# A change to a kernel

A Trainium2 kernel in Tile. Each change is traced through the code before it is run; then its result is given, and at the end why.

## The inputs

From the reference program:

~~~python
kernel_name = 'mk_decoder_preln_d2_seqx_r4_78df49'
~~~

The reference program's inputs, by name, type and shape:

~~~text
x: float32 [8, 256, 512]
ctx_2048: float32 [8, 256, 512]
mask_BxS2_ik0: int32 [8, 256]
L0_attn_w_qkv: float32 [1536, 512]
L0_attn_w_out: float32 [512, 512]
L0_attn_w_c1: float32 [128, 512]
L0_attn_w_c2: float32 [1, 128]
L0_xattn_Wq: float32 [512, 512]
L0_xattn_bq: float32 [512]
L0_xattn_Wk: float32 [512, 512]
L0_xattn_bk: float32 [512]
L0_xattn_Wv: float32 [512, 512]
L0_xattn_bv: float32 [512]
L0_xattn_Wo: float32 [512, 512]
L0_xattn_bo: float32 [512]
L0_xattn_ln_gamma: float32 [512]
L0_xattn_ln_beta: float32 [512]
L0_xattn_residual_scale: float32 []
L0_ffn_gate_weight: float32 [64, 512]
L0_ffn_Wg: float32 [64, 352, 512]
L0_ffn_Wu: float32 [64, 352, 512]
L0_ffn_Wd: float32 [64, 512, 352]
L0_ffn_Sg: float32 [704, 512]
L0_ffn_Su: float32 [704, 512]
L0_ffn_Sd: float32 [512, 704]
L1_attn_in_proj_w: float32 [1284, 512]
L1_attn_conv_w: float32 [768, 4]
L1_attn_conv_b: float32 [768]
L1_attn_dt_bias: float32 [4]
L1_attn_A_log: float32 [4]
L1_attn_D: float32 [4]
L1_attn_norm_w: float32 [512]
L1_attn_out_proj_w: float32 [512, 512]
L1_xattn_gamma: float32 []
L1_ffn_Wr: float32 [512, 8]
L1_ffn_br: float32 [8]
L1_ffn_W1: float32 [512, 2048]
L1_ffn_b1: float32 [2048]
L1_ffn_W2: float32 [2048, 512]
L1_ffn_b2: float32 [512]
L1_ffn_A1: float32 [8, 16, 512]
L1_ffn_B1: float32 [8, 2048, 16]
L1_ffn_A2: float32 [8, 16, 2048]
L1_ffn_B2: float32 [8, 512, 16]
~~~

## The kernel

This version passes the check below. Parts that the changes do not touch are left out, as marked.

~~~python
from contextlib import ExitStack
import numpy as np
import concourse.bass as bass
from concourse import mybir
F32 = mybir.dt.float32
I32 = mybir.dt.int32
U32 = mybir.dt.uint32
U8 = mybir.dt.uint8
BF16 = mybir.dt.bfloat16
AF = mybir.ActivationFunctionType
ALU = mybir.AluOpType
AX = mybir.AxisListType
PSUM = bass.MemoryType.PSUM
DRAM = bass.MemoryType.DRAM
P = 128
B, S, D = 8, 256, 512
T = B * S
NT = T // P
HC = D // P
LN_EPS = 1e-5
HD = 32
SCALE = HD**-0.5
NEG = -1e30
E0, M0, CAP, TOPK, NG, TG = 64, 352, 192, 6, 8, 3
MS, MB = 704, 118
EXPERT_BLOCKS = ((0, 128), (128, 112), (240, 112))
NSLOT = E0 * CAP
NSC = NSLOT // P
BAD = 16384
NH1, NST = 4, 128
E1, F1, R1 = 8, 2048, 16
LORA = 2.0
CONST_W = {
    "ident": P, "lt": P, "gt": P, "le": P, "ones": P,
    "third": HC, "iota": E0, "base": E0,
# ... lines 36 to 47 stand in the diff
        out[name] = (at, at + w)
        at += w
    return out
class Decoder:
    def __init__(self, ctx, tc, a, out):
# ... lines 53 to 55 left out
        self.wpool = ctx.enter_context(tc.tile_pool(name="w", bufs=8))
        self.dram = ctx.enter_context(tc.tile_pool(name="dram", bufs=1, space=DRAM))
    def pool(self, name, bufs=2):
        return self.tc.tile_pool(name=name, bufs=bufs, reuse_waits="tile")
    def psum(self, name):
        return self.tc.tile_pool(name=name, bufs=1, space=PSUM, reuse_waits="tile")
    def bank(self, tag):
        return self.ps.tile([P, 512], F32, tag=tag, name=tag, bufs=4 if tag == "sc" else 2)
    def weight(self, src, n, w, rows=P):
        t = self.wpool.tile([P, 2048], F32, tag="w", name="w")
        v = t[:rows, : n * w].rearrange("p (n w) -> p n w", n=n)
        self.nc.sync.dma_start(v, src)
        return v
    def pin(self, ins):
        return self.tc.keep_in_program_order(ins)
    def mm(self, out, lhs, rhs, start=True, stop=True):
        self.pin(self.nc.tensor.matmul(out, lhs, rhs, start=start, stop=stop))
# ... lines 73 to 76 left out
        for name, (lo, hi) in offsets(CONST_W).items():
# ... lines 78 to 85 left out
        self.col = {k: c[:, lo:hi] for k, (lo, hi) in offsets(COL_W).items()}
        c = self.cpool.tile([P, sum(ROW_W.values())], F32, name="c_rows")
        nc.sync.dma_start(c, a["rows"].partition_broadcast(P))
        self.row = {k: c[:, lo:hi] for k, (lo, hi) in offsets(ROW_W).items()}
        c = self.cpool.tile([P, sum(SMALL_W.values())], F32, name="c_small")
        nc.sync.dma_start(c, a["small"])
        self.small = {k: c[:, lo:hi] for k, (lo, hi) in offsets(SMALL_W).items()}
        self.nhalf = self.cpool.tile([P, 16], F32, name="c_nhalf")
        nc.vector.memset(self.nhalf, -0.5)
    def stage_constants(self, pool, name, widths):
        c = pool.tile([P, sum(widths.values())], F32, name=name)
        self.nc.sync.dma_start(c, self.a[name])
        return {k: c[:, lo:hi] for k, (lo, hi) in offsets(widths).items()}
# ... lines 99 to 106 left out
    def layernorm(self, pool, src, dst=None):
# ... lines 108 to 114 left out
            dst = pool.tile([P, D], F32, tag="xn", name="xn", bufs=3)
        nc.vector.tensor_scalar(dst, src, mv[:, 0:1], r, ALU.subtract, ALU.mult)
        return dst
    def transpose(self, src, dst, n=HC):
        nc = self.nc
        t = self.bank("pt")
        for c in range(n):
            nc.tensor.transpose(t[:, c * P : (c + 1) * P], src[:, c * P : (c + 1) * P], self.ident)
        nc.any.tensor_copy(dst, t[:, : n * P].rearrange("p (c t) -> p c t", c=n))
# ... lines 124 to 137 stand in the diff
        return got
    def diag(self, pool, r, n, tag="dg"):
# ... lines 140 to 147 left out
    def l0_attention(self):
        nc, a = self.nc, self.a
        LEAD = 10
        W = 3 * P // 2
# ... lines 152 to 159 left out
        with ExitStack() as ctx:
# ... lines 161 to 163 left out
            bank = lambda: ps.tile([P, D], F32, tag="mm", name="mm", bufs=2)
# ... lines 165 to 178 left out
            def normal(b):
                made[b]["xn"] = [self.layernorm(pool, self.x[2 * b + i]) for i in range(2)]
            def turn(b):
                xnT = pool.tile([P, HC, S], F32, tag="xnT", name="xnT")
                for i, xn in enumerate(made[b]["xn"]):
                    t = bank()
                    for c in range(HC):
                        blk = slice(c * P, (c + 1) * P)
                        self.pin(nc.tensor.transpose(t[:, blk], xn[:, blk], self.ident))
                    nc.scalar.copy(xnT[:, :, i * P : (i + 1) * P], t.rearrange("p (c t) -> p c t", c=HC))
                made[b]["xnT"] = xnT
# ... lines 190 to 208 left out
            def values(b, i):
                t = bank()
                product([(t, made[b]["xnT"][:, c, i * P : (i + 1) * P], wv[:, c, :]) for c in range(HC)])
                v = made[b][f"v{i}"] = pool.tile([P, D], F32, tag=f"v{i}", name=f"v{i}", bufs=3)
                nc.scalar.copy(v, t)
# ... lines 214 to 261 left out
                parts = pool.tile([P, 2, P], BF16, tag="parts", name="parts")
# ... lines 263 to 274 left out
                t = ps.tile([P, 2 * D], BF16, tag="mm", name="mt", bufs=2)
                for i in range(2):
                    self.pin(nc.tensor.transpose(t[:, i * P : (i + 1) * P], made[b]["parts"][:, i, :], identb))
                mT = made[b]["mT"] = pool.tile([P, S], BF16, tag="mT", name="mT")
# ... lines 279 to 302 left out
            def divide(b, o):
                w = made[b]
                t = bank()
                for h in range(2):
                    g = 2 * o + h
                    self.mm(t[:, half(h)], spread[:, g * P : (g + 1) * P], w["r"])
                nc.vector.tensor_tensor(w[f"o{o}"], w[f"o{o}"], t, ALU.mult)
            def result(b, i):
                w = made[b]
                t = bank()
                product([
                    (t, w[f"o{c // 2}"][:, c % 2 * S + i * P : c % 2 * S + (i + 1) * P], wo[:, c, :])
                    for c in range(HC)
                ])
                x = self.x[2 * b + i]
                nc.vector.tensor_tensor(x, x, t, ALU.add)
# ... lines 319 to 328 left out
            for n in range(-16, 8 * B + 18):
                if n >= -LEAD:
                    step(n)
                for lag, which in ((2, "acc"), (3, "sums")):
                    p = n - lag
                    if p >= 0 and p < 8 * B and p % 2 == 1:
                        outputs(p // 8, p % 8 // 2, which)
# ... lines 336 to 342 stand in the diff
        )
        LO, HI = float(np.exp(np.float32(-50.0))), float(np.exp(np.float32(50.0)))
        head = lambda j: slice(j * HD, (j + 1) * HD)
        half = lambda h: slice(h * S, (h + 1) * S)
        with ExitStack() as ctx:
            one = ctx.enter_context(self.pool("b0c", 1))
            pool = ctx.enter_context(self.pool("b0"))
            ps = ctx.enter_context(self.psum("b0p"))
            bank = lambda: ps.tile([P, D], F32, tag="mm", name="mm", bufs=2)
# ... lines 352 to 355 left out
            upper = one.tile([P, 2 * B], F32, name="upper")
            nc.vector.tensor_copy(upper, mi)
            nc.vector.tensor_scalar(upper, upper, 0.5, HI, ALU.is_gt, ALU.mult)
            nc.vector.tensor_scalar(upper, upper, LO, None, ALU.max)
# ... lines 360 to 379 stand in the diff
                xnT = pool.tile([P, HC, S], F32, tag="xnT", name="xnT", bufs=1)
                for i, xn in enumerate(made[b]["xn"]):
                    t = bank()
                    for c in range(HC):
                        blk = slice(c * P, (c + 1) * P)
                        self.pin(nc.tensor.transpose(t[:, blk], xn[:, blk], self.ident))
                    nc.scalar.copy(xnT[:, :, i * P : (i + 1) * P], t.rearrange("p (c t) -> p c t", c=HC))
                made[b]["xnT"] = xnT
# ... lines 388 to 394 stand in the diff
                        src = [made[b]["xnT"][:, c, :] for c in range(HC)]
                    else:
                        src = [made[b]["ct"][c // 2][:, half(c % 2)] for c in range(HC)]
                    product([(t[:, half(h)], w[:, c, n * P : (n + 1) * P], src[c]) for c in range(HC)])
# ... lines 399 to 404 left out
            def values(b, i):
                t = bank()
                ct = made[b]["ct"]
                product([
# ... lines 409 to 415 stand in the diff
                g, kc = divmod(s, 2)
                w, o = made[b], g % 2 * S
                q, k = w[f"q{g // 2}"], w[f"k{g // 2}"]
                if kc == 0:
                    w["st"] = ps.tile([P, 4, 2, S], F32, tag="st", name="st")
# ... lines 421 to 427 stand in the diff
                nc.vector.scalar_tensor_tensor(e, e, 1.0, low, ALU.max, ALU.mult)
                nc.vector.tensor_scalar(e, e, upper[:, 2 * b + kc : 2 * b + kc + 1], None, ALU.min)
                w[s] = e
            def outputs(b, s):
# ... lines 432 to 438 left out
                for j in range(4):
                    h = slice((4 * g + j) * HD, (4 * g + j + 1) * HD)
                    self.mm(w["acc"][head(j), half(g % 2)], w[f"v{kc}"][:, h], e[:, j, :], kc == 0, kc == 1)
# ... lines 442 to 451 stand in the diff
            def divide(b, o):
                w = made[b]
                t = bank()
                for h in range(2):
                    g = 2 * o + h
                    self.mm(t[:, half(h)], spread[:, g * P : (g + 1) * P], w["r"])
                nc.vector.tensor_tensor(w[f"o{o}"], w[f"o{o}"], t, ALU.mult)
            def result(b, i):
                w = made[b]
                t = bank()
                product([
# ... lines 463 to 469 stand in the diff
                nc.scalar.activation(d, d, AF.Copy, scale=res, accum_out=mu)
                nc.vector.tensor_scalar(mu, mu, -1.0 / D, None, ALU.mult)
                nc.scalar.activation(d, d, AF.Identity, bias=mu)
# ... lines 473 to 477 left out
                nc.gpsimd.tensor_tensor(d, d, self.row["ln_g"], ALU.mult)
                nc.gpsimd.tensor_tensor(d, d, self.row["ln_b"], ALU.add)
                x = self.x[2 * b + i]
                nc.gpsimd.tensor_tensor(x, x, d, ALU.add)
            context(0)
            normal(0)
# ... lines 484 to 569 stand in the diff
                for k in range(TOPK):
                    y = pool.tile([P, D], F32, tag="ye", name="ye", bufs=6)
                    nc.gpsimd.indirect_dma_start(
                        y, None, y_d, bass.IndirectOffsetOnAxis(ap=read[:, k, i : i + 1], axis=0)
                    )
                    nc.vector.scalar_tensor_tensor(
# ... lines 576 to 581 stand in the diff
        nc.vector.tensor_reduce(m, logits, AX.X, ALU.max, negate=True)
        e = pool.tile([P, n], F32, tag=tag + "x", name=tag + "x")
        s = pool.tile([P, 1], F32, tag=tag + "s", name=tag + "s")
        nc.scalar.activation(e, logits, AF.Exp, bias=m, accum_out=s)
        r = pool.tile([P, 1], F32, tag=tag + "r", name=tag + "r")
# ... lines 587 to 700 stand in the diff
        def gather(pair, n):
            w = state.setdefault(pair, {})
            if n == 0:
                w["xgT"] = pool.tile([P, HC, 2 * CAP], F32, tag="xgT", name="xgT")
# ... lines 705 to 710 left out
        def turn(pair, n):
            w = state[pair]
            t = self.bank("pt")
            for c in range(HC):
                blk = slice(c * P, (c + 1) * P)
                self.pin(nc.tensor.transpose(t[:, blk], w[n][:, blk], self.ident))
            nc.any.tensor_copy(w["xgT"][:, :, n * P : (n + 1) * P], t.rearrange("p (c t) -> p c t", c=HC))
# ... lines 718 to 767 left out
        late = []
# ... lines 769 to 784 left out
        for work in late:
# ... lines 786 to 792 left out
        wdt = self.small["wdt"].rearrange("p (c h) -> p c h", c=HC)
        heads = lambda t: t.rearrange("p (h n) -> p h n", h=NH1)
        wide = [P, NH1, P]
# ... lines 796 to 801 left out
            bank = lambda tag: ps.tile([P, D], F32, tag=tag, name=tag, bufs=4 if tag == "sc" else 2)
# ... lines 803 to 808 left out
            def normal(b):
                made[b]["xn"] = [self.layernorm(pool, self.x[2 * b + i]) for i in range(2)]
            def turn(b):
                xnT = made[b]["xnT"] = pool.tile([P, HC, S], F32, tag="xnT", name="xnT")
                for i, xn in enumerate(made[b]["xn"]):
                    t = bank("pt")
                    for c in range(HC):
                        blk = slice(c * P, (c + 1) * P)
                        self.pin(nc.tensor.transpose(t[:, blk], xn[:, blk], self.ident))
                    nc.scalar.copy(xnT[:, :, i * P : (i + 1) * P], t.rearrange("p (c t) -> p c t", c=HC))
# ... lines 819 to 877 left out
                mT = pool.tile(wide, F32, tag="mT", name="mT")
# ... lines 879 to 885 left out
                nc.gpsimd.tensor_tensor(y, each(xb[:, 0, :]), across(self.row["D"]), ALU.mult)
# ... lines 887 to 932 left out
                nc.vector.tensor_tensor(yT, heads(t), across(self.col["norm_w"]), ALU.mult)
            def result(b, i):
                yT = made[b]["yT", i]
                t = bank("mm")
                product([(t, yT[:, c, :], wo[:, c, :]) for c in range(HC)])
                x = self.x[2 * b + i]
                nc.vector.tensor_tensor(x, x, t, ALU.add)
# ... lines 940 to 953 left out
        bias = self.row["dt_bias"].unsqueeze(1).to_broadcast([P, 2, NH1])
        nc.vector.tensor_tensor(v, ps.rearrange("p (i h) -> p i h", i=2), bias, ALU.add)
        nc.vector.scalar_tensor_tensor(u, v, -1.0, v, ALU.mult, ALU.max)
        nc.scalar.activation(u, u, AF.Exp, scale=-1.0)
# ... lines 958 to 968 left out
    def l1_cross(self):
        nc, a = self.nc, self.a
        LEAD = 12
# ... lines 972 to 1005 left out
                parts = pool.tile([P, HC, P], BF16, tag="parts", name="parts")
# ... lines 1007 to 1016 left out
            def turn(u):
                t = ps.tile([P, 2 * D], BF16, tag="s", name="mt", bufs=3)
                for c in range(HC):
                    self.pin(nc.tensor.transpose(t[:, c * P : (c + 1) * P], unit[u]["parts"][:, c, :], identb))
                mT = pool.tile([P, D], BF16, tag="mT", name="mT")
                nc.scalar.copy(mT, t[:, :D])
                unit[u]["mT"] = mT
# ... lines 1024 to 1095 left out
    def l1_ffn(self):
        nc, a = self.nc, self.a
        NF = F1 // P
        G = 2 * P
        w1 = [self.weight(a["W1"][c * P : (c + 1) * P, :].unsqueeze(1), 1, F1) for c in range(HC)]
        w2 = [
# ... lines 1102 to 1108 stand in the diff
            b1 = one.tile([P, F1], F32, name="b1l")
# ... lines 1110 to 1115 stand in the diff
                wts = [pool.tile([P, G], F32, tag=f"wts{k}", name=f"wts{k}") for k in range(2)]
                wsum = pool.tile([P, 2], F32, tag="wsum", name="wsum")
                for i in range(2):
                    xn = self.layernorm(pool, self.x[2 * g + i])
                    tok = slice(i * P, (i + 1) * P)
# ... lines 1121 to 1135 left out
                    base = pool.tile([P, G], F32, tag="base", name="base")
# ... lines 1137 to 1148 left out
                t2 = []
# ... lines 1150 to 1153 left out
                nc.vector.tensor_tensor(t2[0], t2[0], t2[1], ALU.add)
                for i in range(2):
                    tok = slice(i * P, (i + 1) * P)
# ... lines 1157 to 1166 stand in the diff
    def l1_route(self, pool, xnT, hot, wts, wsum, tok):
        nc = self.nc
        wr = self.small["wr"].rearrange("p (c e) -> p c e", c=HC)
        ps = self.bank("mm")
        self.project(ps[:, :E1], lambda c: xnT[:, c, :], lambda c: wr[:, c, :])
        lg = pool.tile([P, E1], F32, tag="lg", name="lg")
        nc.vector.tensor_tensor(lg, ps[:, :E1], self.row["br"], ALU.add)
        probs = self.softmax(pool, lg, E1, "r1")
        top = pool.tile([P, 8], F32, tag="top", name="top")
        nc.vector.max(top, probs)
        ti = pool.tile([P, 8], U32, tag="ti", name="ti")
# ... lines 1178 to 1194 left out
def decode(tc, a, out):
    with ExitStack() as ctx:
        d = Decoder(ctx, tc, a, out)
# ... lines 1198 to 1206 stand in the diff
            d.l1_ffn()
def shape_constants():
    i = np.arange(P)
# ... lines 1210 to 1217 left out
    row = lambda v: np.broadcast_to(v, (P, len(v)))
    parts = {
        "ident": p == f, "lt": p < f, "gt": p > f, "le": p <= f, "ones": np.ones((P, P)),
        "third": np.where(p % HD // 3 == np.arange(HC)[None, :], -1.0, 0.0),
        "iota": row(np.arange(E0)), "base": row(np.arange(E0) * CAP),
        "mask": mask, "keep": keep,
        "cos": np.cos(ang), "sin": np.where(p % 2 == 0, -1.0, 1.0) * np.sin(ang),
# ... lines 1225 to 1229 left out
def layouts(i):
    c = np.ascontiguousarray
    along = lambda v, w=1: v.reshape(-1, P, w).transpose(1, 0, 2).reshape(P, -1)
    feats = lambda w: w.reshape(HC, P, -1).transpose(1, 0, 2).reshape(P, -1)
    flat = lambda v: np.reshape(v, (1, -1))
    ctx = i["ctx_2048"].reshape(T, D)
    proj = i["L1_attn_in_proj_w"].T
    cols = {
# ... lines 1238 to 1255 stand in the diff
        **shape_constants(),
# ... lines 1257 to 1262 stand in the diff
        "Sg": c(i["L0_ffn_Sg"].T), "Su": c(i["L0_ffn_Su"].T), "Sd": c(i["L0_ffn_Sd"].T),
        "Wg": up(i["L0_ffn_Wg"]), "Wu": up(i["L0_ffn_Wu"]), "Wd": c(i["L0_ffn_Wd"].transpose(0, 2, 1)),
        "Wz": c(proj[:, :512]), "Wxbc": c(proj[:, 512:1280]), "wout1": c(i["L1_attn_out_proj_w"].T),
# ... lines 1266 to 1284 left out
~~~

## The check

Each version is built for the chip and then run in the instruction-level simulator with its race detector on. The run must end, and the outputs must be finite and agree with the reference within bounds. A version can fail by a data race, a semaphore race, a deadlock, NaN or inf, wrong values, a read of memory that it has not written, or a refusal by the build. The simulator fills memory that was never written with NaN and refuses most reads of bytes that still belong to an earlier tile. Tile gives a tile its slot at its first write; tiles of one tag take their slots in the order in which the code first writes them, while other ready work may be reordered; a deadlock over slots is found when the kernel is built.

## Change 1, to the kernel above

~~~diff
--- before.py
+++ after.py
@@ -36,12 +36,13 @@
 }
 STAGE0_W = {"mask": 320, "keep": 320, "cos": S, "sin": S}
 NORM_W = {"sel": 56, "spread": HC * P}
-COL_W = {"bq": 4, "bk": 4, "conv_b": 6, "conv_w": 24, "norm_w": 4, "b1": 16}
+COL_W = {"bq": 4, "bk": 4, "conv_b": 6, "conv_w": 24, "norm_w": 4, "b1": 16, "end": 1}
 ROW_W = {
-    "bv": D, "bo": D, "ln_g": D, "ln_b": D, "b2": D, "br": E1,
+    "bv": D, "bo": D, "ln_g": D, "ln_b": D, "br": E1,
     "dt_bias": NH1, "A_log": NH1, "D": NH1, "res": 1, "gamma": 1,
 }
-SMALL_W = {"gate": HC * E0, "wr": HC * E1, "wdt": HC * NH1, "a1": HC * P, "b2l": D}
+SMALL_W = {"gate": HC * E0, "wr": HC * E1, "wdt": HC * NH1}
+FFN_W = {"a1": HC * P, "b2l": D}
 def offsets(widths):
     at, out = 0, {}
     for name, w in widths.items():
@@ -124,14 +125,14 @@
     def project(self, out, lhs, rhs, n=HC):
         for c in range(n):
             self.nc.tensor.matmul(out, lhs(c), rhs(c), start=c == 0, stop=c == n - 1)
-    def nan_clean(self, pool, src, tag, late=False):
+    def nan_clean(self, pool, src, tag, late=False, bufs=2):
         nc = self.nc
         shape = list(src.shape)
         fin = pool.tile(shape, U8, tag="fin", name="fin")
         nc.vector.tensor_scalar(fin, src, 0.0, 0.0, ALU.mult, ALU.is_equal)
-        pos = pool.tile(shape, F32, tag="pos", name="pos")
+        pos = pool.tile(shape, F32, tag="pos", name="pos", bufs=1)
         nc.gpsimd.tensor_scalar(pos, src, 0.0, 1e4, ALU.max, ALU.min)
-        got = pool.tile(shape, F32, tag=tag, name=tag)
+        got = pool.tile(shape, F32, tag=tag, name=tag, bufs=bufs)
         nc.vector.tensor_scalar(got, src, 0.0, -1e4, ALU.min, ALU.max)
         (nc.gpsimd if late else nc.vector).tensor_tensor(got, got, pos, ALU.add)
         nc.vector.copy_predicated(got, fin, src)
@@ -336,7 +337,7 @@
                 for d, work in between[n % 8]:
                     if 0 <= n // 8 + d < B:
                         work(n // 8 + d)
-    def l0_cross(self):
+    def l0_cross(self, front):
         nc, a = self.nc, self.a
         wq, wk, wv, wo = (
             self.weight(a[n].rearrange("(c p) o -> p c o", p=P), HC, D) for n in ("Wq", "Wk", "Wv", "Wo")
@@ -360,20 +361,21 @@
             at = self.stage_constants(one, "norm", NORM_W)
             sel, spread = at["sel"], at["spread"]
             made = {b: {} for b in range(B)}
+            moe = front(one, pool, bank)
             def product(terms):
                 for n, (out, lhs, rhs) in enumerate(terms):
                     self.mm(out, lhs, rhs, start=n == 0, stop=n == len(terms) - 1)
             def context(b):
                 made[b]["ct"] = []
                 for c in range(HC // 2):
-                    t = pool.tile([P, 2 * S], F32, tag="raw", name="raw", bufs=3)
+                    t = pool.tile([P, 2 * S], F32, tag="raw", name="raw")
                     nc.sync.dma_start(
                         t.rearrange("p (c t) -> p c t", c=2),
                         a["ctxT"][2 * c * P : 2 * (c + 1) * P, half(b)].rearrange("(c p) t -> p c t", p=P),
                     )
-                    made[b]["ct"].append(self.nan_clean(pool, t, f"ct{c}", True))
+                    made[b]["ct"].append(self.nan_clean(pool, t, f"ct{c}", True, 1))
             def normal(b):
-                made[b]["xn"] = [pool.tile([P, D], F32, tag="xn", name="xn") for _ in range(2)]
+                made[b]["xn"] = [pool.tile([P, D], F32, tag="xn", name="xn", bufs=3) for _ in range(2)]
                 for i, xn in enumerate(made[b]["xn"]):
                     self.layernorm(pool, self.x[2 * b + i], xn)
             def turn(b):
@@ -388,7 +390,7 @@
             def features(b, name, o):
                 w, bias = (wq, "bq") if name == "q" else (wk, "bk")
                 t = bank()
-                raw = pool.tile([P, 2 * S], F32, tag="raw", name="raw", bufs=3)
+                raw = pool.tile([P, 2 * S], F32, tag="raw", name="raw")
                 for h in range(2):
                     n = 2 * o + h
                     if name == "q":
@@ -409,7 +411,7 @@
                     (t, ct[c // 2][:, c % 2 * S + i * P : c % 2 * S + (i + 1) * P], wv[:, c, :])
                     for c in range(HC)
                 ])
-                raw = pool.tile([P, D], F32, tag="raw", name="raw", bufs=3)
+                raw = pool.tile([P, D], F32, tag="raw", name="raw")
                 nc.vector.tensor_tensor(raw, t, self.row["bv"], ALU.add)
                 made[b][f"v{i}"] = self.nan_clean(pool, raw, f"v{i}", True)
             def scores(b, s):
@@ -421,7 +423,7 @@
                 st = w["st"]
                 for j in range(4):
                     self.mm(st[:, j, kc, :], k[head(j), o + kc * P : o + (kc + 1) * P], q[head(j), o : o + S])
-                e = pool.tile([P, 4, S], F32, tag="e", name="e", bufs=4)
+                e = pool.tile([P, 4, S], F32, tag="e", name="e", bufs=3)
                 nc.scalar.activation(e, st[:, :, kc, :], AF.Exp, scale=SCALE)
                 low = pool.tile([P, 4, S], F32, tag="low", name="low", bufs=1)
                 nc.vector.tensor_scalar(low, e, 1.0, LO, ALU.min, ALU.max)
@@ -442,10 +444,10 @@
                 for j in range(4):
                     self.mm(w["sums"][head(j), :], sel[:, 24 - 8 * g : 56 - 8 * g], e[:, j, :], s == 0, s == 7)
                 if s % 4 == 3:
-                    w[f"o{g // 2}"] = o = pool.tile([P, D], F32, tag=f"o{g // 2}", name=f"o{g // 2}")
+                    w[f"o{g // 2}"] = o = pool.tile([P, D], F32, tag=f"o{g // 2}", name=f"o{g // 2}", bufs=2 - g // 2)
                     nc.scalar.copy(o, w["acc"])
                 if s == 7:
-                    w["r"] = r = pool.tile([P, S], F32, tag="r", name="r")
+                    w["r"] = r = pool.tile([P, S], F32, tag="r", name="r", bufs=1)
                     nc.scalar.copy(r, w["sums"])
                     nc.vector.scalar_tensor_tensor(r, r, 1e-8, r, ALU.mult, ALU.add)
                     nc.vector.reciprocal(r, r)
@@ -463,7 +465,7 @@
                     (t, w[f"o{c // 2}"][:, c % 2 * S + i * P : c % 2 * S + (i + 1) * P], wo[:, c, :])
                     for c in range(HC)
                 ])
-                raw = pool.tile([P, D], F32, tag="raw", name="raw", bufs=3)
+                raw = pool.tile([P, D], F32, tag="raw", name="raw")
                 nc.vector.tensor_tensor(raw, t, self.row["bo"], ALU.add)
                 d = self.nan_clean(pool, raw, "d")
                 mu = pool.tile([P, 1], F32, tag="mu", name="mu")
@@ -484,86 +486,46 @@
             features(0, "k", 0)
             features(0, "k", 1)
             turn(0)
-            context(1)
             for o in range(2):
                 features(0, "q", o)
             for i in range(2):
                 values(0, i)
-            coming = (
-                lambda b: features(b, "k", 0), lambda b: features(b, "k", 1), lambda b: values(b, 0),
-                lambda b: (values(b, 1), turn(b)), lambda b: features(b, "q", 0),
-                lambda b: features(b, "q", 1), None, None,
+            context(1)
+            between = (
+                [(1, lambda b: features(b, "k", 0)), (-3, lambda b: moe["down"](b, 0)), (-2, moe["normal"])],
+                [(1, lambda b: features(b, "k", 1)), (-3, lambda b: moe["down"](b, 1)), (-2, moe["turn"])],
+                [(1, lambda b: values(b, 0)), (-2, moe["route"]), (-2, lambda b: moe["hidden"](b, 0))],
+                [(1, lambda b: values(b, 1)), (1, turn), (-2, lambda b: moe["hidden"](b, 1))],
+                [(-1, lambda b: divide(b, 0)), (1, lambda b: features(b, "q", 0)), (-2, lambda b: moe["hidden"](b, 2))],
+                [(-1, lambda b: divide(b, 1)), (1, lambda b: features(b, "q", 1)), (2, context), (-2, lambda b: moe["hidden"](b, 3))],
+                [(-2, lambda b: moe["hidden"](b, 4)), (-1, lambda b: result(b, 0)), (-2, moe["slots"])],
+                [(-2, lambda b: moe["hidden"](b, 5)), (-1, lambda b: result(b, 1))],
             )
-            for b in range(B + 1):
+            for b in range(B + 3):
                 for s in range(8):
                     if b < B:
                         scores(b, s)
                         if s == 1 and b + 1 < B:
                             normal(b + 1)
-                    if s >= 3 and b < B:
-                        outputs(b, s - 3)
-                    elif s < 3 and b > 0:
-                        outputs(b - 1, s + 5)
-                    if b == B and s > 2:
-                        break
-                    if s in (4, 5) and b > 0:
-                        divide(b - 1, s - 4)
-                    if b + 1 < B and coming[s]:
-                        coming[s](b + 1)
-                    if s == 5 and b + 2 < B:
-                        context(b + 2)
-                    if s > 5 and 0 < b < B:
-                        result(b - 1, s - 6)
-            for o in range(2):
-                divide(B - 1, o)
-            for i in range(2):
-                result(B - 1, i)
+                    p = 8 * b + s - 2
+                    if 0 <= p < 8 * B:
+                        outputs(*divmod(p, 8))
+                    for d, work in between[s]:
+                        if 0 <= b + d < B:
+                            work(b + d)
+                            if work is moe["slots"] and b + d == B - 1:
+                                moe["last"]()
     def l0_moe(self, outer):
         nc, a = self.nc, self.a
         xn_d = self.dram.tile([T, D], F32, name="xn_d")
-        maps = [self.dram.tile([NSLOT, 1], I32, name=f"map{k}_d") for k in range(2)]
         y_d = self.dram.tile([NSLOT, D], F32, name="y_d")
-        sg, su = [], []
-        for src, got in ((a["Sg"], sg), (a["Su"], su)):
-            for c in range(2):
-                got.append(self.weight(src[2 * c * P : 2 * (c + 1) * P, :].rearrange("(c p) m -> p c m", p=P), 2, MS))
-        sd = [
-            self.weight(a["Sd"][: 4 * MB, :].rearrange("(c p) o -> p c o", p=MB), 4, D, rows=MB),
-            self.weight(a["Sd"][4 * MB : 5 * MB, :].unsqueeze(1), 1, D, rows=MB),
-            self.weight(a["Sd"][5 * MB :, :].unsqueeze(1), 1, D, rows=MS - 5 * MB),
-        ]
         keep = outer.enter_context(self.pool("c0k", 1))
         topw = keep.tile([P, NT, 8], F32, name="topw")
         read = keep.tile([P, TOPK, NT], I32, name="read")
         slots = keep.tile([P, NSC], I32, name="slots")
+        self.l0_cross(lambda *pools: self.l0_front(*pools, xn_d, topw, read, slots))
         with ExitStack() as ctx:
-            one = ctx.enter_context(self.pool("c1k", 1))
-            pool = ctx.enter_context(self.pool("c1"))
-            xnT = one.tile([P, HC, T], F32, name="xnT_all")
-            topi = one.tile([P, NT, 8], F32, name="topi")
-            pos = one.tile([P, NT, E0], F32, name="pos")
-            cum = None
-            for i in range(NT):
-                at = slice(i * P, (i + 1) * P)
-                xn = self.layernorm(pool, self.x[i])
-                nc.sync.dma_start(xn_d[at, :], xn)
-                self.transpose(xn, xnT[:, :, at])
-                sel = self.l0_route(pool, xnT[:, :, at], topw[:, i, :], topi[:, i, :])
-                ps = self.bank("mm")
-                if cum is None:
-                    nc.tensor.matmul(ps[:, :E0], self.lt, sel, start=True, stop=True)
-                    cum = sel
-                else:
-                    nc.tensor.matmul(ps[:, :E0], self.ones, cum, start=True, stop=False)
-                    nc.tensor.matmul(ps[:, :E0], self.lt, sel, start=False, stop=True)
-                    new = pool.tile([P, E0], F32, tag="cum", name="cum", bufs=3)
-                    nc.gpsimd.tensor_tensor(new, cum, sel, ALU.add)
-                    cum = new
-                nc.any.tensor_copy(pos[:, i, :], ps[:, :E0])
-            read_back = self.l0_slots(one, pos, cum, topi, read, maps, slots)
-            self.l0_shared(pool, xnT, sg, su, sd)
-            read_back()
-        with ExitStack() as ctx:
+            self.ps = ctx.enter_context(self.psum("ps"))
             self.l0_experts(ctx.enter_context(self.pool("c2")), xn_d, slots, y_d)
         def combine(pool, b):
             for i in (2 * b, 2 * b + 1):
@@ -576,6 +538,158 @@
                         self.x[i], y, topw[:, i, k : k + 1], self.x[i], ALU.mult, ALU.add
                     )
         return combine
+    def l0_front(self, one, pool, bank, xn_d, topw, read, slots):
+        nc, a = self.nc, self.a
+        n_m = -(-MS // MB)
+        rows = lambda m: min(MB, MS - m * MB)
+        up, sd = {"g": [], "u": []}, []
+        for n, name in (("g", "Sg"), ("u", "Su")):
+            for c in range(2):
+                t = self.wpool.tile([P, 2048], F32, tag="w", name="w")
+                v = t[:, : 2 * MS].rearrange("p (c m) -> p c m", c=2)
+                nc.sync.dma_start(v, a[name][2 * c * P : 2 * (c + 1) * P, :].rearrange("(c p) m -> p c m", p=P))
+                up[n].append(v)
+                m = len(sd)
+                sd.append(t[:MB, 2 * MS : 2 * MS + D])
+                nc.sync.dma_start(sd[m], a["Sd"][m * MB : (m + 1) * MB, :])
+        for m in range(4, n_m):
+            sd.append(one.tile([P, D], F32, name=f"sd{m}")[: rows(m), :])
+            nc.sync.dma_start(sd[m], a["Sd"][m * MB : m * MB + rows(m), :])
+        maps = [self.dram.tile([NSLOT, 1], I32, name=f"map{k}_d") for k in range(2)]
+        by_lane = lambda m: m.rearrange("(p i) o -> p (i o)", p=P)
+        zero = one.tile([P, NSC], I32, name="zero")
+        nc.vector.memset(zero, 0)
+        for m in maps:
+            nc.sync.dma_start(by_lane(m), zero)
+        tok = one.tile([P, NT], I32, name="tok")
+        nc.gpsimd.iota(tok, [[P, NT]], base=0, channel_multiplier=1)
+        token = one.tile([P, NT], F32, name="token")
+        nc.vector.tensor_copy(token, tok)
+        nc.vector.tensor_scalar(token, token, 1.0, None, ALU.add)
+        cum = one.tile([P, E0], F32, name="cum")
+        nc.vector.memset(cum, 0.0)
+        late = one.tile([P, E0], F32, name="late")
+        nc.vector.memset(late, 0.0)
+        work = {}
+        def normal(b):
+            work[b] = {"xn": [self.layernorm(pool, self.x[2 * b + i]) for i in range(2)]}
+            for i, xn in enumerate(work[b]["xn"]):
+                nc.sync.dma_start(xn_d[(2 * b + i) * P : (2 * b + i + 1) * P, :], xn)
+        def turn(b):
+            xnT = work[b]["xnT"] = pool.tile([P, HC, S], F32, tag="mT", name="mT", bufs=1)
+            for i, xn in enumerate(work[b]["xn"]):
+                t = bank()
+                for c in range(HC):
+                    blk = slice(c * P, (c + 1) * P)
+                    self.pin(nc.tensor.transpose(t[:, blk], xn[:, blk], self.ident))
+                nc.scalar.copy(xnT[:, :, i * P : (i + 1) * P], t.rearrange("p (c t) -> p c t", c=HC))
+        def route(b):
+            w = work[b]
+            gate = self.small["gate"].rearrange("p (c e) -> p c e", c=HC)
+            t = bank()
+            lo = t[:, : 2 * E0].rearrange("p (i e) -> p i e", i=2)
+            for i in range(2):
+                for c in range(HC):
+                    self.mm(lo[:, i, :], w["xnT"][:, c, i * P : (i + 1) * P], gate[:, c, :], c == 0, c == HC - 1)
+            w["topi"] = topi = pool.tile([P, 2, 8], F32, tag="topi", name="topi")
+            w["sel"] = self.l0_choose(pool, lo, topw[:, 2 * b : 2 * b + 2, :], topi)
+        def slot(b):
+            w = work[b]
+            t = bank()
+            pos = pool.tile([P, 2, E0], F32, tag="pos_e", name="pos_e", bufs=1)
+            for i in range(2):
+                sel = w["sel"][:, i, :]
+                at = t[:, i * E0 : (i + 1) * E0]
+                self.mm(at, self.ones, cum, True, False)
+                self.mm(at, self.lt, sel, False, True)
+                nc.vector.tensor_tensor(cum, cum, sel, ALU.add)
+                nc.vector.scalar_tensor_tensor(late, sel, token[:, 2 * b + i : 2 * b + i + 1], late, ALU.mult, ALU.max)
+            nc.scalar.copy(pos, t[:, : 2 * E0].rearrange("p (i e) -> p i e", i=2))
+            past = pool.tile([P, 2, E0], F32, tag="past", name="past", bufs=1)
+            nc.vector.tensor_scalar(past, pos, CAP - 1.0, float(BAD), ALU.is_ge, ALU.mult)
+            nc.vector.scalar_tensor_tensor(
+                pos, pos, CAP - 1.0, self.base.unsqueeze(1).to_broadcast([P, 2, E0]), ALU.min, ALU.add
+            )
+            nc.vector.tensor_tensor(pos, pos, past, ALU.add)
+            every = [P, 2, TOPK, E0]
+            hit = pool.tile([P, 4, S], F32, tag="low", name="hit", bufs=1)
+            hit = hit.rearrange("p j t -> p (j t)")[:, : 2 * TOPK * E0].rearrange("p (i k e) -> p i k e", i=2, k=TOPK)
+            nc.vector.tensor_tensor(
+                hit, self.iota.unsqueeze(1).unsqueeze(1).to_broadcast(every),
+                w["topi"][:, :, :TOPK].unsqueeze(3).to_broadcast(every), ALU.is_equal,
+            )
+            nc.vector.tensor_tensor(hit, hit, pos.unsqueeze(2).to_broadcast(every), ALU.mult)
+            both = pool.tile([P, 2, TOPK], F32, tag="both", name="both")
+            nc.vector.tensor_reduce(both, hit, AX.X, ALU.add)
+            code = pool.tile([P, 2, TOPK], I32, tag="code", name="code")
+            nc.vector.tensor_copy(code, both)
+            nc.vector.tensor_scalar(
+                read[:, :, 2 * b : 2 * b + 2].rearrange("p k i -> p i k"), code, BAD - 1, None, ALU.bitwise_and
+            )
+            write = lanes(code, [P, 2, TOPK], "c")
+            for i in range(2):
+                for k in range(TOPK):
+                    nc.gpsimd.indirect_dma_start(
+                        maps[k % 2], bass.IndirectOffsetOnAxis(ap=write[:, i, k : k + 1], axis=0),
+                        tok[:, 2 * b + i : 2 * b + i + 1], None, bounds_check=NSLOT - 1, oob_is_err=False,
+                    )
+        def lanes(code, shape, tag, n=P):
+            new = lambda name: pool.tile(shape, I32, tag=tag + name, name=tag + name)[:n]
+            lane, col, write, far = (new(name) for name in ("lane", "col", "write", "far"))
+            nc.vector.tensor_scalar(lane, code, P - 1, None, ALU.bitwise_and)
+            nc.vector.tensor_scalar(col, code, 7, P - 1, ALU.logical_shift_right, ALU.bitwise_and)
+            nc.vector.scalar_tensor_tensor(write, lane, float(NSC), col, ALU.mult, ALU.add)
+            nc.vector.tensor_scalar(far, code, BAD, None, ALU.bitwise_and)
+            nc.vector.tensor_tensor(write, write, far, ALU.add)
+            return write
+        def last():
+            t = bank()
+            self.mm(t[:E0, :1], cum, self.ones[:, :1])
+            self.pin(nc.tensor.transpose(t[:E0, P : 2 * P], late, self.ident))
+            who = pool.tile([P, 1], F32, tag="who", name="who")
+            nc.vector.tensor_reduce(who[:E0], t[:E0, P : 2 * P], AX.X, ALU.max)
+            nc.vector.tensor_scalar(who[:E0], who[:E0], -1.0, None, ALU.add)
+            tok = pool.tile([P, 1], I32, tag="whoi", name="whoi")
+            nc.vector.tensor_copy(tok[:E0], who[:E0])
+            at = pool.tile([P, 1], F32, tag="at", name="at")
+            nc.vector.tensor_scalar(at[:E0], t[:E0, :1], float(CAP), float(BAD), ALU.is_lt, ALU.mult)
+            nc.vector.tensor_scalar(at[:E0], at[:E0], self.col["end"][:E0], None, ALU.add)
+            code = pool.tile([P, 1], I32, tag="whoc", name="whoc")
+            nc.vector.tensor_copy(code[:E0], at[:E0])
+            write = lanes(code[:E0], [P, 1], "l", E0)
+            nc.gpsimd.indirect_dma_start(
+                maps[0], bass.IndirectOffsetOnAxis(ap=write, axis=0),
+                tok[:E0], None, bounds_check=NSLOT - 1, oob_is_err=False,
+            )
+            parts = [pool.tile([P, NSC], I32, tag=f"part{k}", name=f"part{k}", bufs=1) for k in range(2)]
+            for part, m in zip(parts, maps):
+                nc.sync.dma_start(part, by_lane(m))
+            nc.gpsimd.tensor_tensor(slots, parts[0], parts[1], ALU.add)
+        def hidden(b, m):
+            w = work[b]
+            if m == 0:
+                w["hT"] = pool.tile([P, n_m, S], F32, tag="hT", name="hT", bufs=1)
+            n = rows(m)
+            t = bank()
+            for h, name in enumerate("gu"):
+                for c in range(HC):
+                    self.mm(
+                        t[:n, h * S : (h + 1) * S], up[name][c // 2][:, c % 2, m * MB : m * MB + n],
+                        w["xnT"][:, c, :], c == 0, c == HC - 1,
+                    )
+            act = pool.tile([P, S], F32, tag="act", name="act")
+            nc.scalar.activation(act[:n], t[:n, :S], AF.Silu)
+            nc.vector.tensor_tensor(w["hT"][:n, m, :], act[:n], t[:n, S:], ALU.mult)
+        def down(b, i):
+            t = bank()
+            for m in range(n_m):
+                self.mm(t, work[b]["hT"][: rows(m), m, i * P : (i + 1) * P], sd[m], m == 0, m == n_m - 1)
+            x = self.x[2 * b + i]
+            nc.vector.tensor_tensor(x, x, t, ALU.add)
+        return {
+            "normal": normal, "turn": turn, "route": route, "slots": slot, "last": last,
+            "hidden": hidden, "down": down,
+        }
     def softmax(self, pool, logits, n, tag):
         nc = self.nc
         m = pool.tile([P, 1], F32, tag=tag + "m", name=tag + "m")
@@ -587,114 +701,48 @@
         nc.vector.reciprocal(r, s)
         nc.vector.tensor_scalar(e, e, r, None, ALU.mult)
         return e
-    def l0_route(self, pool, xnT, topw, topi):
+    def l0_choose(self, pool, logits, topw, topi):
         nc = self.nc
-        gate = self.small["gate"].rearrange("p (c e) -> p c e", c=HC)
-        ps = self.bank("mm")
-        self.project(ps[:, :E0], lambda c: xnT[:, c, :], lambda c: gate[:, c, :])
-        sco = self.softmax(pool, ps[:, :E0], E0, "rt")
-        gs = pool.tile([P, NG], F32, tag="gs", name="gs")
-        nc.vector.tensor_reduce(gs, sco.rearrange("p (g e) -> p g e", g=NG), AX.X, ALU.max)
-        g8 = pool.tile([P, 8], F32, tag="g8", name="g8")
-        nc.vector.max(g8, gs)
-        nc.vector.memset(g8[:, TG:], -1.0)
-        gm = pool.tile([P, NG], F32, tag="gm", name="gm")
-        nc.vector.match_replace(gm, g8, gs, -2.0)
+        wide = [P, 2, E0]
+        groups = lambda t: t.rearrange("p i (g e) -> p i g e", g=NG)
+        new = lambda tag, w, dt=F32: pool.tile([P, 2, w], dt, tag=tag, name=tag, bufs=1)
+        top = new("rtm", 1)
+        nc.vector.tensor_reduce(top[:, :, 0], logits, AX.X, ALU.max, negate=True)
+        sco = new("sco", E0)
+        total = new("rts", 1)
+        for i in range(2):
+            nc.scalar.activation(
+                sco[:, i, :], logits[:, i, :], AF.Exp, bias=top[:, i, :], accum_out=total[:, i, :]
+            )
+        nc.vector.reciprocal(total, total)
+        nc.vector.tensor_tensor(sco, sco, total.to_broadcast(wide), ALU.mult)
+        gs = new("gs", NG)
+        nc.vector.tensor_reduce(gs, groups(sco), AX.X, ALU.max)
+        g8 = new("g8", 8)
+        gm = new("gm", NG)
+        for i in range(2):
+            nc.vector.max(g8[:, i, :], gs[:, i, :])
+        nc.vector.memset(g8[:, :, TG:], -1.0)
+        for i in range(2):
+            nc.vector.match_replace(gm[:, i, :], g8[:, i, :], gs[:, i, :], -2.0)
         nc.vector.tensor_scalar(gm, gm, -1.5, None, ALU.is_lt)
-        tmp = pool.tile([P, E0], F32, tag="tmp", name="tmp")
+        tmp = new("tmp", E0)
         nc.vector.tensor_tensor(
-            tmp.rearrange("p (g e) -> p g e", g=NG), sco.rearrange("p (g e) -> p g e", g=NG),
-            gm.unsqueeze(2).to_broadcast([P, NG, E0 // NG]), ALU.mult,
+            groups(tmp), groups(sco), gm.unsqueeze(3).to_broadcast([P, 2, NG, E0 // NG]), ALU.mult
         )
-        nc.vector.max(topw, tmp)
-        ti = pool.tile([P, 8], U32, tag="ti", name="ti")
-        nc.vector.max_index(ti, topw, tmp)
+        ti = new("ti", 8, U32)
+        for i in range(2):
+            nc.vector.max(topw[:, i, :], tmp[:, i, :])
+            nc.vector.max_index(ti[:, i, :], topw[:, i, :], tmp[:, i, :])
         nc.vector.tensor_copy(topi, ti)
-        t8 = pool.tile([P, 8], F32, tag="t8", name="t8")
+        t8 = new("t8", 8)
         nc.vector.tensor_copy(t8, topw)
-        nc.vector.memset(t8[:, TOPK:], -1.0)
-        sel = pool.tile([P, E0], F32, tag="sel", name="sel", bufs=3)
-        nc.vector.match_replace(sel, t8, tmp, -2.0)
+        nc.vector.memset(t8[:, :, TOPK:], -1.0)
+        sel = new("sel", E0)
+        for i in range(2):
+            nc.vector.match_replace(sel[:, i, :], t8[:, i, :], tmp[:, i, :], -2.0)
         nc.vector.tensor_scalar(sel, sel, -1.5, None, ALU.is_lt)
         return sel
-    def l0_slots(self, pool, pos, cum, topi, read, maps, slots):
-        nc = self.nc
-        zero = pool.tile([P, NSC], I32, name="zero")
-        nc.vector.memset(zero, 0)
-        by_lane = lambda m: m.rearrange("(p i) o -> p (i o)", p=P)
-        for m in maps:
-            nc.sync.dma_start(by_lane(m), zero)
-        ps = self.bank("mm")
-        nc.tensor.matmul(ps[:, :E0], self.ones, cum, start=True, stop=True)
-        last = pool.tile([P, E0], F32, name="last")
-        nc.vector.tensor_scalar(last, ps[:, :E0], -1.0, None, ALU.add)
-        bad = pool.tile([P, NT, E0], F32, name="bad")
-        nc.vector.tensor_tensor(bad, pos, last.unsqueeze(1).to_broadcast([P, NT, E0]), ALU.not_equal)
-        nc.vector.scalar_tensor_tensor(bad, pos, CAP - 1.0, bad, ALU.is_ge, ALU.mult)
-        nc.vector.scalar_tensor_tensor(
-            pos, pos, CAP - 1.0, self.base.unsqueeze(1).to_broadcast([P, NT, E0]), ALU.min, ALU.add
-        )
-        nc.vector.scalar_tensor_tensor(pos, bad, float(BAD), pos, ALU.mult, ALU.add)
-        both = pool.tile([P, TOPK, NT], F32, name="both")
-        for k in range(TOPK):
-            nc.vector.tensor_tensor(
-                bad, self.iota.unsqueeze(1).to_broadcast([P, NT, E0]),
-                topi[:, :, k : k + 1].to_broadcast([P, NT, E0]), ALU.is_equal,
-            )
-            nc.vector.tensor_tensor(bad, bad, pos, ALU.mult)
-            nc.vector.tensor_reduce(both[:, k, :], bad, AX.X, ALU.add)
-        code = pool.tile([P, TOPK, NT], I32, name="code")
-        nc.vector.tensor_copy(code, both)
-        nc.vector.tensor_scalar(read, code, BAD - 1, None, ALU.bitwise_and)
-        lane = pool.tile([P, TOPK, NT], I32, name="lane")
-        nc.vector.tensor_scalar(lane, code, P - 1, None, ALU.bitwise_and)
-        col = pool.tile([P, TOPK, NT], I32, name="col")
-        nc.vector.tensor_scalar(col, code, 7, P - 1, ALU.logical_shift_right, ALU.bitwise_and)
-        write = pool.tile([P, TOPK, NT], I32, name="write")
-        nc.vector.scalar_tensor_tensor(write, lane, float(NSC), col, ALU.mult, ALU.add)
-        nc.vector.tensor_scalar(code, code, BAD, None, ALU.bitwise_and)
-        nc.vector.tensor_tensor(write, write, code, ALU.add)
-        tok = pool.tile([P, NT], I32, name="tok")
-        nc.gpsimd.iota(tok, [[P, NT]], base=0, channel_multiplier=1)
-        for i in range(NT):
-            for k in range(TOPK):
-                nc.gpsimd.indirect_dma_start(
-                    maps[k % 2], bass.IndirectOffsetOnAxis(ap=write[:, k, i : i + 1], axis=0),
-                    tok[:, i : i + 1], None, bounds_check=NSLOT - 1, oob_is_err=False,
-                )
-        def read_back():
-            parts = [pool.tile([P, NSC], I32, name=f"part{k}") for k in range(2)]
-            for part, m in zip(parts, maps):
-                nc.sync.dma_start(part, by_lane(m))
-            nc.gpsimd.tensor_tensor(slots, parts[0], parts[1], ALU.add)
-        return read_back
-    def l0_shared(self, pool, xnT, sg, su, sd):
-        nc = self.nc
-        n_m = -(-MS // MB)
-        for b in range(B):
-            tok = slice(b * S, (b + 1) * S)
-            hT = pool.tile([P, n_m, S], F32, tag="hT", name="hT")
-            for m in range(n_m):
-                w = min(MB, MS - m * MB)
-                ps = self.bank("sc")
-                for n, wt in enumerate((sg, su)):
-                    self.project(
-                        ps[:w, n * S : (n + 1) * S],
-                        lambda c: wt[c // 2][:, c % 2, m * MB : m * MB + w], lambda c: xnT[:, c, tok],
-                    )
-                act = pool.tile([P, S], F32, tag="act", name="act", bufs=3)
-                nc.scalar.activation(act[:w], ps[:w, :S], AF.Silu)
-                nc.vector.tensor_tensor(hT[:w, m, :], act[:w], ps[:w, S : 2 * S], ALU.mult)
-            for i in range(2):
-                ps = self.bank("mm")
-                for m in range(n_m):
-                    w = min(MB, MS - m * MB)
-                    wt = sd[0][:, m, :] if m < 4 else sd[m - 3][:, 0, :]
-                    nc.tensor.matmul(
-                        ps, hT[:w, m, i * P : (i + 1) * P], wt, start=m == 0, stop=m == n_m - 1
-                    )
-                x = self.x[2 * b + i]
-                nc.vector.tensor_tensor(x, x, ps, ALU.add)
     def l0_experts(self, pool, xn_d, slots, y_d):
         nc, a = self.nc, self.a
         state = {}
@@ -1102,7 +1150,6 @@
             self.weight(a["W2"][4 * c * P : 4 * (c + 1) * P, :].rearrange("(c p) o -> p c o", p=P), 4, D)
             for c in range(NF // 4)
         ]
-        a1 = self.small["a1"].rearrange("p (c r) -> p c r", c=HC)
         with ExitStack() as ctx:
             one = ctx.enter_context(self.pool("f0c", 1))
             pool = ctx.enter_context(self.pool("f0"))
@@ -1110,6 +1157,10 @@
             nc.sync.dma_start(b1, a["B1"])
             a2 = one.tile([P, NF, P], F32, name="a2l")
             nc.sync.dma_start(a2, a["A2"].rearrange("p (c r) -> p c r", c=NF))
+            low = self.stage_constants(one, "ffn", FFN_W)
+            a1 = low["a1"].rearrange("p (c r) -> p c r", c=HC)
+            b2 = one.tile([P, D], F32, name="b2")
+            nc.sync.dma_start(b2, a["b2"].partition_broadcast(P))
             for g in range(T // G):
                 xnT = pool.tile([P, HC, G], F32, tag="xnT", name="xnT")
                 hot = [pool.tile([P, G], F32, tag=f"hot{k}", name=f"hot{k}") for k in range(2)]
@@ -1157,10 +1208,10 @@
                     ps = self.bank("mm")
                     for f in range(NF):
                         nc.tensor.matmul(ps, mix[:, f, tok], w2[f // 4][:, f % 4, :], start=f == 0, stop=False)
-                    nc.tensor.matmul(ps, t2[0][:, tok], self.small["b2l"], start=False, stop=True)
+                    nc.tensor.matmul(ps, t2[0][:, tok], low["b2l"], start=False, stop=True)
                     x = self.x[2 * g + i]
                     nc.vector.scalar_tensor_tensor(
-                        x, self.row["b2"], wsum[:, i : i + 1], x, ALU.mult, ALU.add
+                        x, b2, wsum[:, i : i + 1], x, ALU.mult, ALU.add
                     )
                     nc.vector.tensor_tensor(x, x, ps, ALU.add)
                     nc.sync.dma_start(self.out[(2 * g + i) * P : (2 * g + i + 1) * P, :], x)
@@ -1198,9 +1249,7 @@
         d.load_constants()
         with ExitStack() as late:
             d.l0_attention()
-            d.l0_cross()
-            with d.psum("ps") as d.ps:
-                combine = d.l0_moe(late)
+            combine = d.l0_moe(late)
             d.l1_mamba(combine)
         d.l1_cross()
         with d.psum("ps2") as d.ps:
@@ -1238,18 +1287,19 @@
         "bq": along(i["L0_xattn_bq"]), "bk": along(i["L0_xattn_bk"]),
         "conv_b": along(i["L1_attn_conv_b"]), "conv_w": along(i["L1_attn_conv_w"], 4),
         "norm_w": along(i["L1_attn_norm_w"]), "b1": along(i["L1_ffn_b1"]),
+        "end": np.arange(1, P + 1, dtype=np.float32)[:, None] * CAP - 1,
     }
     rows = {
         "bv": i["L0_xattn_bv"], "bo": i["L0_xattn_bo"], "ln_g": i["L0_xattn_ln_gamma"],
-        "ln_b": i["L0_xattn_ln_beta"], "b2": i["L1_ffn_b2"], "br": i["L1_ffn_br"],
+        "ln_b": i["L0_xattn_ln_beta"], "br": i["L1_ffn_br"],
         "dt_bias": i["L1_attn_dt_bias"], "A_log": i["L1_attn_A_log"], "D": i["L1_attn_D"],
         "res": i["L0_xattn_residual_scale"], "gamma": i["L1_xattn_gamma"],
     }
     small = {
         "gate": feats(i["L0_ffn_gate_weight"].T), "wr": feats(i["L1_ffn_Wr"]),
-        "wdt": feats(proj[:, 1280:]), "a1": feats(i["L1_ffn_A1"].reshape(P, D).T),
-        "b2l": i["L1_ffn_B2"].transpose(0, 2, 1).reshape(P, D),
+        "wdt": feats(proj[:, 1280:]),
     }
+    ffn = {"a1": feats(i["L1_ffn_A1"].reshape(P, D).T), "b2l": i["L1_ffn_B2"].transpose(0, 2, 1).reshape(P, D)}
     up = lambda w: c(w.reshape(E0, M0, HC, P).transpose(0, 3, 2, 1)).reshape(E0, P, HC * M0)
     return {
         "x": c(i["x"].reshape(T, D)), "ctx": c(ctx), "ctxT": c(ctx.T), "maskT": c(i["mask_BxS2_ik0"].reshape(2 * B, P).T),
@@ -1257,6 +1307,7 @@
         "cols": np.concatenate([cols[k] for k in COL_W], axis=1),
         "rows": np.concatenate([flat(rows[k]) for k in ROW_W], axis=1),
         "small": np.concatenate([small[k] for k in SMALL_W], axis=1),
+        "ffn": np.concatenate([ffn[k] for k in FFN_W], axis=1), "b2": flat(i["L1_ffn_b2"]),
         "wqkv": c(i["L0_attn_w_qkv"].T), "wout0": c(i["L0_attn_w_out"].T),
         "Wq": c(i["L0_xattn_Wq"].T), "Wk": c(i["L0_xattn_Wk"].T),
         "Wv": c(i["L0_xattn_Wv"].T), "Wo": c(i["L0_xattn_Wo"].T),
~~~

### Trace

1. Hunks in order.
 - Widths: `COL_W` gains `end`; `ROW_W` drops `b2`; `SMALL_W` drops `a1` and `b2l`, now in `FFN_W`.
 - `nan_clean`: `pos` gets bufs=1, `got` gets `bufs`.
 - `l0_cross(front)`: `raw` 3→2, `ct*` 1, `xn` 3, `e` 4→3, `o1` 1, `r` 1; outputs lag 3→2; a `between` schedule over B+3 trips.
 - `l0_moe`: routing and shared expert move to `l0_front`, run inside the cross pools; `self.ps` opens only for the experts.
 - `l0_front`: Sd parts packed into the weight tiles, `cum`, `late`, two maps, tags `mT`, `hT`, `low` (as `hit`), `pos_e`, `past`, bank tag `mm`.
 - `l0_choose`: routing for two token tiles at once.
 - `l1_ffn`, `layouts`: `ffn`, `b2` and `end` supplied; `decode` drops the `l0_cross` call and the `ps` pool.

2. New names. `cols["end"]` is [128,1] with (e+1)*192-1 and is concatenated by `COL_W` order. `ffn` is 512+512 wide, as `FFN_W` says. `b2` is flat (1,512), loaded with `partition_broadcast(P)` before the loop. Whether an omitted `l1_ffn` line rebinds `low` is not visible. All printed uses close.

3. Weight tiles. Four of `Wq..Wo` plus four from `l0_front` make 8, equal to bufs=8. Each holds 2*704=1408 columns, then Sd at 1408..1920, within 2048. `sd` indices run 0..3, then 4 and 5 with 118 and 704-590=114 rows. `down` reads `sd[m]` with `hT[: rows(m), m]`, so no unwritten partition is read.

4. PSUM. `st` is 4*2*256*4 = 8 KiB, four banks; `mm` takes two, `acc` and `sums` one each if single: eight. The front adds only `mm`. Experts open `ps` (pt 2, mm 2, sc 4) after the cross pools close. In `slots`, the second group's start clears bits in its bank, but group one is already complete, and the Trainium skill's PSUM page says only bits are cleared, not data. The same covers `hidden` and `last`.

5. Lag 2 and `e` bufs=3. Step n runs `scores(n)` and then `outputs(n-2)`. Writing e(n) needs e(n-3), consumed at step n-1. Closed.
 `o1(b)` is written by outputs(b,7) at trip b+1, s=1; `o1(b-1)` is last read by result(b-1,1) at trip b, s=7. `o0(b)` is written at trip b, s=5 while o0(b-1) lives to s=7: two bufs needed and given. `r(b)` is written at trip b+1, s=1; r(b-1) is last read at trip b, s=5. All close.

6. `ct*` with one buffer. In trip b, `features(b+1,"k")` run at s=0,1 and `values(b+1)` at s=2,3; `context(b+2)` comes at s=5. In the prologue `context(1)` follows `values(0,1)`. In `context`, `features` and `values` the `raw` slots drain through `nan_clean`, whose targets wait only on earlier PE work. Closed.

7. Tag `xn`, three buffers: does it deadlock? In trip b (2..6), s=0: `moe["normal"](b-2)` writes A and B. At s=1 `normal(b+1)` runs before `between[1]`, writing C and then D. D needs A's slot, and A is read by the transposes of `moe["turn"](b-2)`, later in the code.
 The PE chain before that turn is scores(b,1), outputs, `features(b+1,"k",1)` and `down(b-3,1)`. None reads D; D is first read by `turn(b+1)` at s=3. Their bank releases are vector or scalar work that also does not need D. Only PE work is visibly pinned, and in the slot order only later `xn` tiles must follow D, so D's write can be scheduled after the moe turn. No cycle follows.

8. The single-buffer front tiles. `mT(b)` is written at trip b+2, s=1, last read by hidden(b,5) at s=7; next write trip b+3, s=1. `hT(b)` is filled at s=2..7 and read by `down` at trip b+3, s=0,1, before the next fill at s=2. `sel` spans s=2 to s=6. `hit` uses 2*6*64=768 of 1024 elements of tag `low`, and its last reader is the reduce. The last trip, b=10, does down(7). Closed.

9. x values. `result(b,1)` finishes at trip b+1, s=7; the front's layernorm of x follows at trip b+2, s=0; `down` adds at trip b+3. This matches the old order: normalise first, add later.

10. Slot arithmetic. Old code kept a token with pos >= 191 only if it was the last. New code marks every pos >= 191 with BAD, and `last` writes (e+1)*192-1 when the count is at least 192. Count exactly 192: that token is skipped by `slots` and written by `last`. `late` holds the max of token+1, so `who`-1 is the last token. An empty expert gives -1 but carries BAD=16384, above NSLOT-1=12287, thus dropped. Max code is 28671, exact in fp32. `(code>>7)&127` removes BAD, and `far` restores it. `read` masks it off, giving the capped slot as before.
 `cum` is read by the i=0 matmul before its add, and i=1 sees the new value; `lt` is exclusive, so positions agree.

11. Maps. Zeroing DMAs come first, then the indirect writes, then `last` into `maps[0]`, then the read-back. The accesses are to DRAM tiles, so their order is tracked. Slot 191 is written only by `last`, so the sum of the two maps is sound. `last` runs at trip 9, s=6, after slot(7). `tok` in `last` is local, and `slot` keeps the outer one.

12. Operands. `hit` has three free dims; the vector page's `s3s3d3` layout admits 3-D patterns. `max` takes 8 or more inputs per call. The two gpsimd compute instructions written in `l0_front`, iota and the `slots` sum, touch only SBUF. `transpose(t[:E0, P:2*P], late)` is [128,64]→[64,128]. Indirect offsets are [P,1] or [64,1].

13. SBUF bytes per partition.
 - Weights 65536, x 32768 (16 residual tiles), visible constants 3088+236+8280+1216+64=12884, keep 1280.
 - `one`: 2272+64+64+384+4096+64+64+256+256=7520.
 - `pool`: raw 4096, xn 6144, xnT 4096, ct 4096, fin 1024, pos 2048, q and k 16384 (two bufs assumed), v 8192, e 12288, low 4096, o 6144, r 1024, d 4096, mT 4096, hT 6144, act 2048: 86016.
 - Choose 1872, slot and last tiles about 2560.
 Total 210436, before padding, against about 208 KiB. Less than 2.5 KiB remains for layernorm statistics and omitted constants. The sum fits on what is printed but is not proved.

14. Weighing. No certain fault was found. The riskiest access is D's write into A's `xn` slot, closed by `self.pin(nc.tensor.transpose(t[:, blk], xn[:, blk], self.ident))` in the moe turn, whose predecessors do not need D. Space is the main remaining risk, then a slot deadlock. The forecast is a pass.

Verdict before the run: it passes the check (chance of passing: 77 in 100).

### Result

The version passed the check.

## Why change 1 passed

A near version was refused by the build:

~~~text
AssertionError: tensor_scalar partition size mismatch: AP[0] has 128 partitions, AP[1] has 64 partitions
  line 526, in l0_moe: self.l0_cross(lambda *pools: self.l0_front(*pools, xn_d, topw, read, slots))
  line 517, in l0_cross: moe["last"]()
  line 658, in last: write = lanes(code[:E0], [P, 1])
  line 638, in lanes: nc.vector.tensor_scalar(lane, code, P - 1, None, ALU.bitwise_and)
~~~

From that version to this one (the hunks that bear on the fault; 6 others are left out):

~~~diff
--- before.py
+++ after.py
@@ -626,5 +627,5 @@
                 read[:, :, 2 * b : 2 * b + 2].rearrange("p k i -> p i k"), code, BAD - 1, None, ALU.bitwise_and
             )
-            write = lanes(code, [P, 2, TOPK])
+            write = lanes(code, [P, 2, TOPK], "c")
             for i in range(2):
                 for k in range(TOPK):
@@ -633,7 +634,7 @@
                         tok[:, 2 * b + i : 2 * b + i + 1], None, bounds_check=NSLOT - 1, oob_is_err=False,
                     )
-        def lanes(code, shape):
-            new = lambda tag: pool.tile(shape, I32, tag=tag, name=tag)
-            lane, col, write, far = (new(f"{tag}{len(shape)}") for tag in ("lane", "col", "write", "far"))
+        def lanes(code, shape, tag, n=P):
+            new = lambda name: pool.tile(shape, I32, tag=tag + name, name=tag + name)[:n]
+            lane, col, write, far = (new(name) for name in ("lane", "col", "write", "far"))
             nc.vector.tensor_scalar(lane, code, P - 1, None, ALU.bitwise_and)
             nc.vector.tensor_scalar(col, code, 7, P - 1, ALU.logical_shift_right, ALU.bitwise_and)
@@ -656,7 +657,7 @@
             code = pool.tile([P, 1], I32, tag="whoc", name="whoc")
             nc.vector.tensor_copy(code[:E0], at[:E0])
-            write = lanes(code[:E0], [P, 1])
+            write = lanes(code[:E0], [P, 1], "l", E0)
             nc.gpsimd.indirect_dma_start(
-                maps[0], bass.IndirectOffsetOnAxis(ap=write[:E0], axis=0),
+                maps[0], bass.IndirectOffsetOnAxis(ap=write, axis=0),
                 tok[:E0], None, bounds_check=NSLOT - 1, oob_is_err=False,
             )
~~~

The place most easily broken is `last`, the only caller that hands `lanes` fewer than 128 partitions: `write = lanes(code[:E0], [P, 1], "l", E0)`, with `E0` = 64. In `lanes`, `new = lambda name: pool.tile(shape, I32, tag=tag + name, name=tag + name)[:n]` cuts all four scratch tiles to those 64 partitions. So `lane`, `col`, `write` and `far` match `code` in every instruction, and `write` goes to the indirect DMA already 64 rows long, beside `tok[:E0]`.

The near version lacked `[:n]`: `lane` was 128 partitions while `code[:E0]` was 64. The build stopped at `nc.vector.tensor_scalar(lane, code, P - 1, None, ALU.bitwise_and)` with "AP[0] has 128 partitions, AP[1] has 64 partitions". The rule is the message's: the operands of a `tensor_scalar` must cover equal partition counts. The call from `slot` passes `code` with all 128 and gets tiles of 128 (here by the default `n=P`, in the near version uncut), so it satisfies the rule in both versions.

The other risks close in the code. No map slot is given more than one token, `e` with three buffers is consumed two steps later, and each single-buffer front tile is read for the last time before its next write. The pass covers build and simulator only.

On a chip. No chip run of this version is shown, and a pass in the simulator leaves that open.

The trace in hindsight. Steps 5, 8, 10 and 13 recount correctly, the last to 210436 bytes before padding, of about 208 KiB. No single step decided the forecast; steps 7 and 8 closed the slot questions, and step 10 the rewritten slot rule.

The gap is step 12: it notes offsets of "[64,1]" but never compares the partition counts inside `lanes`, exactly where the near version failed.

The result settles the doubts left open: space in step 13 fits, the third `xn` buffer in step 7 builds without a cycle, and `low` in step 2 works. Step 4 assumed single `acc` and `sums` banks, and step 13 assumed two buffers for `q` and `k`; both rested on lines left out.

To carry over. When a helper that allocates full-height scratch tiles gains a caller with a sliced operand, check inside the helper that every output is cut to the same partition count as its input.
